# A change to a kernel

A Trainium2 kernel in raw Bass. Each change is traced through the code before it is run; then its result is given, and at the end why.

## The inputs

From the reference program:

~~~python
kernel_name = 'mk_adaln_ffn_d2_seqx_r8_0a114b'
~~~

The reference program's inputs, by name, type and shape:

~~~text
x: float32 [32, 32, 256]
cond_2048: float32 [32, 256]
L0_cond_b: float32 [256]
L0_ffn_attn_norm_w: float32 [256]
L0_ffn_q_w: float32 [2048, 256]
L0_ffn_k_w: float32 [512, 256]
L0_ffn_v_w: float32 [512, 256]
L0_ffn_o_w: float32 [256, 2048]
L0_ffn_q_norm_w: float32 [128]
L0_ffn_k_norm_w: float32 [128]
L0_ffn_ffn_norm_w: float32 [256]
L0_ffn_gate_w: float32 [8, 256]
L0_ffn_wg: float32 [8, 176, 256]
L0_ffn_wu: float32 [8, 176, 256]
L0_ffn_wd: float32 [8, 256, 176]
L1_cond_ada_w: float32 [256, 1536]
L1_cond_ada_b: float32 [1536]
L1_cond_qkv_w: float32 [256, 6144]
L1_cond_qkv_b: float32 [6144]
L1_cond_out_w: float32 [2048, 256]
L1_cond_out_b: float32 [256]
L1_cond_ffn_w1: float32 [256, 1024]
L1_cond_ffn_b1: float32 [1024]
L1_cond_ffn_w2: float32 [1024, 256]
L1_cond_ffn_b2: float32 [256]
L1_ffn_A: float32 [8, 64, 256]
L1_ffn_B: float32 [8, 256, 64]
L1_ffn_Wr: float32 [8, 256]
L1_ffn_br: float32 [8]
~~~

## The kernel

This version passes the check below. Parts that the changes do not touch are left out, as marked.

~~~python
from contextlib import ExitStack
import numpy as np
import concourse.bass as bass
from concourse import mybir
ALU = mybir.AluOpType
ACT = mybir.ActivationFunctionType
F32 = mybir.dt.float32
U32 = mybir.dt.uint32
F32R = mybir.dt.float32r
AX_X = mybir.AxisListType.X
P = 128
D = 256
DH = 128
DK = D // P
BATCH, SEQ = 32, 32
TOK = BATCH * SEQ
TILES = TOK // P
BT = P // SEQ
HQ, HKV = 16, 4
REP = HQ // HKV
BANK = 512
CHUNKS = TOK // BANK
CB = BANK // SEQ
CT = BANK // P
QKV0 = 2 * HKV * DH + HQ * DH
NPROJ = QKV0 // BANK
NE, INTER = 8, 176
EI = NE * INTER
MI = EI // P
GROUPS = HQ // 4
MLP = 4 * D
MM = MLP // P
RANK = 64
ER = NE * RANK
MR = ER // P
# ... lines 36 to 38 left out
WSLOTS = 6
RAWS = 4
STREAM = 3 * D
SS = 3
# ... lines 43 to 55 left out
def build_program(nc, x_tok, x_T, cond_T, cols, consts, rope_w, w_qkv0, w_o0, w_gate0, w_moe, w_ada,
                  w_attn1, w_ffn1, w_lora, w_r, out):
    with ExitStack() as ctx:
# ... lines 59 to 71 left out
        act_hi = sb("act_hi", [P, DK, TOK], F32R)
        act_lo = sb("act_lo", [P, DK, TOK], F32R)
# ... lines 74 to 82 left out
        bd = sb("bd", [P, 2, 16, BT, SEQ])
# ... lines 84 to 97 left out
        rt = sb("rt", [P, 10, TILES, NE])
        ridx = sb("ridx", [P, TILES, 8], U32)
        bst = sb("bst", [P, TILES, 8])
        ps = ctx.enter_context(nc.psum_tensor("ps", [P, 8, BANK], F32))
        comb_dram = nc.dram_tensor("comb_dram", [2, NE, TOK], F32, kind="Internal").ap()
        def c_(name, k=0, n=1):
            return col[:, COLS[name][0] + k:COLS[name][0] + k + n]
        def k_(name):
            return cst[:, CONSTS[name][0]:CONSTS[name][1]]
        ident = k_("ident")
# ... lines 108 to 112 left out
        hn = yT[:].rearrange("p m n -> p (m n)").rearrange("p (t n) -> p t n", t=TILES)
        attnT4 = attnT.rearrange("p (h b q) -> p h b q", h=HQ, b=BT)
        ropew = sm_e[:].rearrange("p h k -> p (h k)").rearrange("p (i d) -> p i d", i=4)
        wada = bd[:].rearrange("p r a b c -> p (r a b c)")[:, 0:DK * 6 * D].rearrange("p (m n) -> p m n", m=DK)
# ... lines 117 to 123 left out
        NQK = QKV0 - BANK
        NR = 5
        PAIR = 2
# ... lines 127 to 132 left out
        odd = scratch[:, 2 * SEQ + 4:2 * SEQ + 6]
        block_mask = scratch[:, 3 * SEQ:5 * SEQ].rearrange("p (s l) -> p s l", s=PAIR)
        raw_, qr, kn, r2, qkT, v0_ = carve([NR * BANK, NQK, BANK, BANK, NQK, 2 * BANK])
# ... lines 136 to 142 stand in the diff
        cb = cb_.rearrange("p (r n) -> p r n", r=3)
        qT1, kT1 = carve([4 * BANK, 4 * BANK])
        v1_ = work[:, 8 * BANK:16 * BANK]
# ... lines 146 to 154 left out
        cb1 = work[:, 0:4 * TOK].rearrange("p (r n) -> p r n", r=MR)
        h1 = bd[:].rearrange("p r a b c -> p (r a b c)").rearrange("p (r n) -> p r n", n=BANK)
        selT = work[:, 4 * TOK + 6 * BANK:5 * TOK + 6 * BANK]
# ... lines 158 to 195 left out
        s_combT_ready = sem("combT_ready")
        s_hm_ready = sem("hm_ready")
        s_hm_used = sem("hm_used")
        s_slice_lo = sem("slice_lo")
# ... lines 200 to 204 left out
        s_slice_hi = sem("slice_hi")
# ... lines 206 to 208 left out
        s_h2_hi = sem("h2_hi")
# ... lines 210 to 214 left out
        s_ada_mm = sem("ada_mm")
        s_bd_zero = sem("bd_zero")
# ... lines 217 to 232 left out
        s_s0 = sem("s0")
        s_qkT_in_psum = sem("qkT_in_psum")
        s_qkT_copied = sem("qkT_copied")
        s_pv0_copied = sem("pv0_copied")
        s_s0_shifted = sem("s0_shifted")
        s_e0 = sem("e0")
        s_hid_attn = sem("hid_attn")
        s_gsh = sem("gsh")
        s_gexp = sem("gexp")
        s_combT_psum = sem("combT_psum")
        s_moe_g = sem("moe_g")
        s_hu_ready = sem("hu_ready")
        s_sg_ready = sem("sg_ready")
        s_moe_u = sem("moe_u")
# ... lines 247 to 264 left out
        s_dve_chain = sem("dve_chain")
# ... lines 266 to 268 left out
        s_hm32 = sem("hm32")
# ... lines 270 to 276 left out
        s_hnT = sem("hnT")
        s_h2_f32 = sem("h2_f32")
        s_h2_ready = sem("h2_ready")
        s_hn_ready = sem("hn_ready")
        s_glog = sem("glog")
        s_comb = sem("comb")
# ... lines 283 to 300 left out
        QK = NPROJ - 1
        ORDER = (QK - 1, *range(QK - 1), QK)
        QK_BANK = (2, 3, 0, 1, 2)
        Y_FIRST, Y_REST = slice(0, 2), slice(2, TILES)
# ... lines 305 to 310 left out
        NM = CHUNKS * MI
        NF = CHUNKS * MM
        NL = CHUNKS * MR
        HD = DH // 2
        MOE = ([(m, c) for c in range(CHUNKS) for m in range(SS)]
               + [(m, c) for m in range(SS, MI - SS) for c in range(CHUNKS)]
# ... lines 317 to 322 stand in the diff
        def down_turn(f):
            return UNIT[f - SS, CHUNKS - 1] + 3
        Z_BEHIND = (4, 6, 8, 10)
# ... lines 326 to 338 left out
        def parts_of(n, f):
            if MI <= n < MI + MM:
                slot = SLICE_SLOT[f // 2]
                return tuple(w[:, slot, f % 2, :].rearrange("p (a b) -> p a b", b=P) for w in (w_hi, w_lo))
            return strm_hi[:, f % SS], strm_lo[:, f % SS]
        def conv_out(q, b, tiles):
# ... lines 345 to 347 left out
            dst = hid[rows].rearrange("p t (e s i c) -> p s c e i t", e=4, s=PAIR, c=2)
# ... lines 349 to 357 left out
        def _(sp):
# ... lines 359 to 374 left out
            def spread(dst, layer, m, width, done_sem, s=slice(0, TOK)):
                lo, at = m * P, 0
# ... lines 377 to 385 left out
                for e, at, n in parts:
                    sp.dma_start(dst[at:at + n, :], comb_dram[layer, e:e + 1, s].broadcast_to([n, s.stop - s.start])).then_inc(done_sem, 16)
# ... lines 388 to 421 left out
            for f in range(SS, MM + MR - 1):
                sp.wait_ge(s_slice_lo, MI + f - SS + 1)
                src = w_ffn1[f] if f < MM else w_lora[f - MM]
                sp.dma_start(raw_t[:, f % SS, 0:2 * D], src).then_inc(ld_slice[f % SS], 16)
            for c in range(CHUNKS):
                s = slice(c * BANK, (c + 1) * BANK)
                sp.wait_ge(s_selT_ready, c + 1)
                sp.dma_start(comb_dram[1, :, s], selT[0:NE, s]).then_inc(st_comb, 16)
# ... lines 430 to 438 left out
        def _(pool):
            G = nc.gpsimd
            done = [0]
            def link(ins):
                done[0] += 1
                ins.then_inc(s_pool_chain, 1)
                pool.wait_ge(s_pool_chain, done[0])
            def inv_root(dst, src, n, scale, eps, done_sem):
                link(G.tensor_scalar(dst, src, scale, eps, ALU.mult, ALU.add))
                G.tensor_tensor(dst, dst, half[:, 0:n], ALU.pow).then_inc(done_sem, 1)
# ... lines 449 to 452 left out
            def slice_lo(n, f, parts, last=True):
                pool.wait_ge(s_slice_hi, n + 1)
                hi, lo = parts_of(n, f)
                ins = G.tensor_tensor(flat(lo[:, 0:parts, :]), raw_t[:, f % SS, 0:parts * P],
                                      flat(f32(hi[:, 0:parts, :])), ALU.subtract)
                if last:
                    ins.then_inc(s_slice_lo, 1)
            link(G.memset(half[:], -0.5))
            pool.wait_ge(s_toep, BT)
            for i in range(NPROJ):
                piece_lo(i, raw0(i), i)
            def stats0(t):
                pool.wait_ge(s_squares, (4 * QK + 1) * t + 1)
                inv_root(stat[:, 8 + t:9 + t], stat[:, t:t + 1], 1, 1.0 / D, 1e-6, s_yrstd)
                r = stat[:, 8 + t:9 + t]
                pool.wait_ge(s_yrstd, t + 1)
                for a, n in ((0, HKV), (HKV, HQ)):
                    pool.wait_ge(s_squares, (4 * QK + 1) * t + 1 + HKV if a == 0 else (4 * QK + 1) * (t + 1))
                    if t >= 2:
                        pool.wait_ge(s_s0_taken, t - 1)
                        pool.wait_ge(s_roped, QK * (t - 1))
                    dst = nrt[:, t % 2, a:a + n]
                    link(G.tensor_scalar(dst, ssq[:, t % 2, a:a + n], r, r, ALU.mult, ALU.mult))
                    link(G.tensor_scalar(dst, dst, 1.0 / DH, 1e-6, ALU.mult, ALU.add))
                    link(G.tensor_tensor(dst, dst, half[:, 0:n], ALU.pow))
                    G.tensor_scalar(nrm[:, t % 2, a:a + n], dst, r, 1.0 if a == 0 else DH ** -0.5,
                                    ALU.mult, ALU.mult).then_inc(s_nrm_ready, 1)
# ... lines 480 to 492 stand in the diff
                G.tensor_tensor(act_lo[:, :, s], h2[:, :, s], f32(act_hi[:, :, s]),
                                ALU.subtract).then_inc(s_h2_ready, 1)
            def up_lo(f):
                slice_lo(f, f, 4)
            def down_part_lo(f):
# ... lines 498 to 516 stand in the diff
                    if n == down_turn(f):
                        down_part_lo(f)
                if n in PIECE_TURNS:
                    i = PIECE_TURNS.index(n)
                    piece_lo(NPROJ + i, raw_p[:, i % RAWS, :], i)
            def mod_lo(n, t, src, done_sem):
                pool.wait_ge(s_mod_hi, n + 1)
                G.tensor_tensor(act_lo[:, :, t * P:(t + 1) * P], src.rearrange("p (m n) -> p m n", m=DK),
                                f32(act_hi[:, :, t * P:(t + 1) * P]), ALU.subtract).then_inc(done_sem, 1)
            def rstd_ln(t):
# ... lines 527 to 531 left out
                link(G.tensor_scalar(r, bst[:, t, 7:8], 1.0, 1e-6, ALU.mult, ALU.add))
                link(G.tensor_tensor(r, r, half[:, 0:1], ALU.pow))
                G.tensor_scalar(stat[:, t:t + 1], bst[:, t, 6:7], r, -1.0, ALU.mult, ALU.mult).then_inc(s_lrstd, 1)
# ... lines 535 to 559 left out
            G.tensor_tensor(flat(strm_lo[:, MM % SS, 2:4, :]), raw_t[:, 0, 2 * D:3 * D],
                            flat(f32(strm_hi[:, MM % SS, 2:4, :])), ALU.subtract).then_inc(s_slice_lo, 1)
# ... lines 562 to 564 left out
        def _(act):
            A = nc.scalar.activation
            squares = [0]
            def square(src, n, total):
                if squares[0] >= 3:
                    act.wait_ge(s_squares, squares[0] - 2)
                A(junk[:, squares[0] % 3, 0:n], src, ACT.Square, accum_out=total).then_inc(s_squares, 1)
                squares[0] += 1
            def piece_hi(i, raw_slot, slot):
                act.wait_ge(ld_piece[raw_slot], 16 * ((i - NPROJ) // RAWS + 2))
                A(flat(w_hi[:, slot]), raw_p[:, raw_slot, :], ACT.Copy).then_inc(s_piece_hi, 1)
            def slice_hi(n, f, parts, last=True):
                uses = f // SS + 1 if n < MI else (MI - 1 - f % SS) // SS + 1 + f // SS + 1
                act.wait_ge(ld_slice[f % SS], 16 * uses)
                ins = A(flat(parts_of(n, f)[0][:, 0:parts, :]), raw_t[:, f % SS, 0:parts * P], ACT.Copy)
                if last:
                    ins.then_inc(s_slice_hi, 1)
            def down_part_hi(f):
                A(down_hi[:, f % SS, :], raw_t[:, f % SS, 2 * D:3 * D], ACT.Copy).then_inc(s_down_hi, 1)
# ... lines 584 to 587 left out
            act.dma_start(shifts[SEQ * (BT - 1):P, 0:run - SEQ], flat_w(BT - 1, run - SEQ)).then_inc(ld_shifts, 16)
            edge_w = bass.AP(tensor=cols.tensor, offset=cols.offset + (P - 1) * NCOLS + COLS["convw"][0] + SEQ,
                             ap=[[1, SEQ], [1, SEQ]])
            act.dma_start(shifts[SEQ * (BT - 1):P, run - SEQ:run], edge_w).then_inc(ld_shifts, 16)
            def piece0_hi(i):
                act.wait_ge(ld_piece[i] if i < RAWS else ld_late[i - RAWS], 16)
                A(flat(w_hi[:, i]), raw0(i), ACT.Copy).then_inc(s_piece_hi, 1)
            def take_conv(tiles):
                for q in range(PAIR):
                    for b in range(BT):
                        A(*conv_out(q, b, tiles), ACT.Copy).then_inc(s_y_act, 1)
            def take_y(t):
                act.wait_ge(s_ytok_T, t + 1)
                for m in range(DK):
                    A(act_hi[:, m, t * P:(t + 1) * P], ps[:, Y_BANK, m * P:(m + 1) * P], ACT.Copy,
                      scale=c_("anw", m)).then_inc(s_yhi, 1)
            def square_y(t):
                square(hid[:, t, :], D, stat[:, t:t + 1])
            def exp0(t):
                act.wait_ge(s_s0_shifted, t + 1)
                A(sm_e[:], sm_s[:], ACT.Exp).then_inc(s_e0, 1)
            def take_proj(t, k):
# ... lines 610 to 612 left out
                if k == NPROJ - 1:
# ... lines 614 to 616 left out
                    A(v0[:, t % 2, :], src, ACT.Copy, scale=stat[:, 8 + t:9 + t]).then_inc(s_v0_ready, 1)
# ... lines 618 to 620 left out
                if t >= 1:
                    act.wait_ge(s_roped, QK * (t - 1) + k if k else QK * t)
                A(raw[:, k, :], src, ACT.Copy).then_inc(s_raw_ready, 1)
                if k == 0 and t >= 1:
                    exp0(t - 1)
# ... lines 626 to 642 stand in the diff
            def norm_h(t):
                act.wait_ge(s_frstd, t + 1)
# ... lines 645 to 655 stand in the diff
                for b in range(BT):
                    act.wait_ge(s_pv0, BT * t + b + 1)
                    A(attnT4[:, :, b, :], ps[:, 4 + b, :].rearrange("p (h q) -> p h q", h=HQ),
                      ACT.Copy).then_inc(s_pv0_copied, 1)
# ... lines 660 to 664 left out
            take_y(0)
            square_y(0)
# ... lines 667 to 669 left out
            for s in range(TILES + 1):
                if s < TILES:
                    take_proj(s, 0)
                if s == TILES:
                    square_h(EARLY - 1)
# ... lines 675 to 684 stand in the diff
                        take_proj(s, k)
                if 1 <= s < TILES:
                    take_pv0(s - 1)
                if s < TILES:
                    for k in range(3, NPROJ):
                        take_proj(s, k)
                    take_qkT(s)
                if 2 <= s < TILES:
# ... lines 693 to 706 stand in the diff
                    act.wait_ge(s_hm_used, n - 1)
                A(hid_hi[:, n % 2, :], hm[:, n % 3, :], ACT.Copy).then_inc(s_hm_hi, 1)
            def gate(n):
# ... lines 710 to 733 stand in the diff
                        slice_hi(f, f, 4)
                    if n == down_turn(f):
                        act.wait_ge(s_hm_used, n - 2)
                        down_part_hi(f)
# ... lines 738 to 740 left out
            def apply1(t):
# ... lines 742 to 744 left out
                A(z[:, t % 2, :], xres[:, t, :], ACT.Identity, scale=stat[:, 32 + t:33 + t],
# ... lines 746 to 748 left out
            hidden_hi(NM - 1)
            def take_x1(t):
                act.wait_ge(s_zT, t + 1)
                src = ps[:, 6 + t % 2, 0:D].rearrange("p (m n) -> p m n", m=DK)
                A(xT[:, :, t * P:(t + 1) * P], src, ACT.Copy).then_inc(s_xT1_copied, 1)
            def mod_hi(n, t, src):
                act.wait_ge(s_mod, n + 1)
                A(act_hi[:, :, t * P:(t + 1) * P], src.rearrange("p (m n) -> p m n", m=DK),
                  ACT.Copy).then_inc(s_mod_hi, 1)
            def take_x2(t):
                act.wait_ge(s_x2T, t + 1)
                A(x2s_at(t), ps[:, (2 if t < CT else 4) + t % 2, 0:D], ACT.Copy).then_inc(s_x2s_copied, 1)
            def mod2_hi(t):
                mod_hi(TILES + t, t, mt2[:, t % 4, :])
            def take_proj1(u):
                j = UNITS[u][0]
                for k in range(12):
# ... lines 766 to 779 left out
                    if k < 8:
                        if k == 0 and u >= 1:
                            act.wait_ge(s_s1, u)
                        dst, b = (qT1, "bq") if k < 4 else (kT1, "bk")
                        h = k % 4
                        A(dst[:, h * BANK:(h + 1) * BANK], src, ACT.Identity,
                          bias=c_(b, 4 * j + h)).then_inc(s_q1_copied, 1)
                    else:
                        if k == 8 and u >= 2:
                            act.wait_ge(s_pv1, 4 * (u - 1))
                        A(v1[:, u % 2, k - 8, :], src, ACT.Copy).then_inc(s_q1_copied, 1)
# ... lines 791 to 810 left out
            def last_piece():
                i = NP1 - 1
                used_sem, count = piece_free(i)
# ... lines 814 to 816 left out
            for u in range(U):
# ... lines 818 to 832 left out
                for i in TAKEN[u]:
                    used_sem, count = piece_free(i) if i >= WSLOTS else (s_hm_used, NM)
# ... lines 835 to 911 left out
        def _(dve):
# ... lines 913 to 931 left out
            for r in range(4):
# ... lines 933 to 935 left out
                dst = toep[:, i].rearrange("p i m s l -> p (i m) s l")
# ... lines 937 to 942 left out
            def y_lo(t):
                dve.wait_ge(s_yhi, DK * (t + 1))
                s = slice(t * P, (t + 1) * P)
                for m in range(DK):
                    V.scalar_tensor_tensor(act_lo[:, m, s], ps[:, Y_BANK, m * P:(m + 1) * P], c_("anw", m),
                                           f32(act_hi[:, m, s]), ALU.mult, ALU.subtract).then_inc(s_ylo, 1)
# ... lines 949 to 953 left out
            for i in range(4):
                V.tensor_tensor(tables[:, i, :], k_("cos" if i % 2 == 0 else "sin"), ropew[:, i, :],
                                ALU.mult).then_inc(s_tables_ready, 1)
            dve.wait_ge(s_tables_ready, 4)
            V.tensor_copy(ident_r[:], ident).then_inc(s_mask_ready, 1)
            V.tensor_copy(causal_r[:], k_("causal")).then_inc(s_mask_ready, 1)
            def rope(t):
                for k in range(QK):
                    m = QK * t + k
                    at = (k + 1) % QK
                    dve.wait_ge(s_raw_ready, QK * t + at + 1)
                    src = raw[:, at, :]
                    i = 0
                    if k == 0 and t >= 1:
                        dve.wait_ge(s_qkT_in_psum, QK * t)
# ... lines 969 to 977 left out
                    halves = "p h (x d) -> p h x d"
# ... lines 979 to 988 left out
            def softmax0_tail(t):
                softmax_ratio(s_e0, t + 1)
                if t >= 1:
                    dve.wait_ge(s_pv0, BT * t)
                V.transpose(flat(pT[:]), flat(sm_e[:])).then_inc(s_bd0, 1)
            def softmax1_tail(u):
# ... lines 995 to 997 left out
                for b in range(BT):
                    rows = slice(SEQ * b, SEQ * (b + 1))
                    V.transpose(bd[rows, u % 2, :, b, :], sm_e[rows]).then_inc(s_bd1, 1)
            def softmax0_head(t):
                dve.wait_ge(s_nrm_ready, 2 * t + 2)
                dve.wait_ge(s_s0, t + 1)
                V.tensor_tensor(sm_s[:], ps[:, 4, :].rearrange("p (h k) -> p h k", h=HQ),
                                over(nrm[:, t % 2, HKV:HKV + HQ], SEQ), ALU.mult).then_inc(s_s0_taken, 1)
                dve.wait_ge(s_s0_taken, t + 1)
                link(V.tensor_reduce(sm_m[:], sm_s[:], AX_X, ALU.max))
                V.tensor_tensor(sm_s[:], sm_s[:], over(sm_m[:], SEQ), ALU.subtract).then_inc(s_s0_shifted, 1)
# ... lines 1009 to 1015 stand in the diff
                dve.wait_ge(s_squares, (4 * QK + 1) * t + 1)
                V.tensor_tensor(hid[:, t, :], ps[:, 7, 0:D], hid[:, t, :], ALU.add).then_inc(s_hid_attn, 1)
            for s in range(TILES):
# ... lines 1019 to 1022 left out
                if s == 0:
                    dve.wait_ge(s_ada_mm, 1)
                    V.tensor_tensor(ada[:], ps[:, 4, 0:NADA * BATCH].rearrange("p (n b) -> p n b", n=NADA),
                                    over(c_("adab", 0, NADA), BATCH), ALU.add).then_inc(s_ada_ready, 1)
                    dve.wait_ge(s_ada_ready, 1)
                    for i in (DK, 4 * DK):
                        link(V.tensor_scalar(ada[:, i:i + DK, :], ada[:, i:i + DK, :], 1.0, None, ALU.add))
                if s < TILES - 1:
                    y_lo(s + 1)
# ... lines 1032 to 1042 stand in the diff
                    link(V.tensor_tensor(rt[:, 0, g], logits, rep(bias, g.stop - g.start), ALU.add))
                    src = rt[:, 0, g]
                link(V.tensor_reduce(bst[:, g, 0], src, AX_X, ALU.max))
                return V.tensor_tensor(rt[:, 1, g], src, over(bst[:, g, 0], NE), ALU.subtract)
            def probs_value(g):
                link(V.tensor_reduce(bst[:, g, 1], rt[:, 2, g], AX_X, ALU.add))
                link(V.reciprocal(bst[:, g, 2], bst[:, g, 1]))
                link(V.tensor_tensor(rt[:, 3, g], rt[:, 2, g], over(bst[:, g, 2], NE), ALU.mult))
                for t in range(g.start, g.stop):
                    ins = V.max(rt[:, 4, t, :], rt[:, 3, t, :])
                link(ins)
            def probs_index(g):
                for t in range(g.start, g.stop):
                    ins = V.max_index(ridx[:, t, :], rt[:, 4, t, :], rt[:, 3, t, :])
                link(ins)
# ... lines 1058 to 1069 stand in the diff
                link(V.reciprocal(bst[:, g, 4], bst[:, g, 3]))
                link(V.tensor_tensor(rt[:, 6, g], rt[:, 4, g], over(bst[:, g, 4], NE), ALU.mult))
                link(one_hot(rt[:, 7, g], 0, g))
                link(one_hot(rt[:, 8, g], 1, g))
# ... lines 1074 to 1080 stand in the diff
                dve.wait_ge(s_hu_ready, n + 1)
                if m < SS and c == 1:
                    dve.wait_ge(ld_cb_second[m], 32)
                else:
                    dve.wait_ge(ld_cb[m % SS], 32 * (m // SS + 1))
                if n >= 3:
                    dve.wait_ge(s_hm_ready, n - 2)
                V.tensor_tensor(hm[:, n % 3, :], hu[:, n % 2, :], cb[:, m % SS, c * BANK:(c + 1) * BANK],
                                ALU.mult).then_inc(s_hm32, 1)
            def weigh_lo(n):
                dve.wait_ge(s_hm_hi, n + 1)
                V.tensor_tensor(hid_lo[:, n % 2, :], hm[:, n % 3, :], f32(hid_hi[:, n % 2, :]),
                                ALU.subtract).then_inc(s_hm_ready, 1)
            def weigh(n):
                weigh_hi(n)
                weigh_lo(n)
            def residual1(a):
                c = 2 * a // CT
                dve.wait_ge(s_hm_used, (UNIT[MI - 1, 0] + 1, NM)[c])
# ... lines 1100 to 1106 left out
            def ln_apply(dst, src, t, r, done_sem):
                V.tensor_scalar(dst, src, bst[:, t, 6:7], stat[:, r + t:r + t + 1], ALU.subtract,
                                ALU.mult).then_inc(done_sem, 1)
            def modulate(src, n, t, dst, ring, scale, shift, done_sem):
                four = "p (m b l) -> p m b l"
                b4 = slice(BT * t, BT * (t + 1))
                m4 = dst.rearrange(four, m=DK, b=BT)
                if t >= ring:
                    dve.wait_ge(done_sem, t - ring + 1)
                link(V.tensor_tensor(m4, src.rearrange(four, m=DK, b=BT),
                                     over(ada[:, scale * DK:(scale + 1) * DK, b4], SEQ), ALU.mult))
                V.tensor_tensor(m4, m4, over(ada[:, shift * DK:(shift + 1) * DK, b4], SEQ), ALU.add).then_inc(s_mod, 1)
            def ln1_stats(t):
                dve.wait_ge(s_x1_ready, t // 2 + 1)
                ln_stats(xres[:, t, :], t, s_lnst)
# ... lines 1122 to 1140 stand in the diff
                        dve.wait_ge(ld_xtok, 16)
                    t2 = slice(2 * n - 8, 2 * n - 6)
                    V.tensor_tensor(xres[:, t2, :], xres[:, t2, :], hid[:, t2, :], ALU.add).then_inc(s_xh, 1)
                if n == NM - 2:
# ... lines 1145 to 1147 left out
                if n == NM - 1:
                    residual1(1)
                    ln1_stats(2)
                weigh_lo(n)
# ... lines 1152 to 1176 left out
            def add_out(u):
                j, c = UNITS[u]
                dve.wait_ge(s_out1, 4 * (u + 1))
                for m in range(DK):
                    dst, src = yT[:, m, c * BANK:(c + 1) * BANK], ps[:, 6 + m, :]
                    if j == 0:
                        ins = V.tensor_copy(dst, src)
                    else:
                        ins = V.tensor_tensor(dst, src, dst, ALU.add)
                    ins.then_inc(s_acc1, 1)
# ... lines 1187 to 1311 left out
        def _(pe):
# ... lines 1313 to 1315 left out
            def split_mm(dst, terms, start=True, stop=True, **flags):
                for i, (ah, al, bh, bl) in enumerate(terms):
                    mm(dst, ah, bh, start=start and i == 0, stop=False, **flags)
                    mm(dst, ah, bl, start=False, stop=False, **flags)
                    last = mm(dst, al, bh, start=False, stop=stop and i == len(terms) - 1, **flags)
                return last
# ... lines 1322 to 1324 left out
            for m in range(DK):
                for g in range(PAIR):
                    for r in range(2):
                        at = r * BANK // 2
                        for q in range(2 * PAIR):
                            c, s = divmod(q, PAIR)
                            pick = ident.rearrange("p (g s i c) -> p g s c i", g=PAIR, s=PAIR, c=2)[:, g, s, c]
                            dst = ps[SEQ * q:SEQ * (q + 1), 4 + PAIR * m + g, at:at + BANK // 2]
# ... lines 1333 to 1347 left out
            def conv_taken(rounds):
                pe.wait_ge(s_y_act, PAIR * BT * rounds)
                pe.wait_ge(s_y_dve, PAIR * BT * rounds)
            def keep_warm(n, bank, at=0):
                for _ in range(n):
                    nc.tensor.transpose(ps[:, bank, at:at + P], ident, ident)
            def turn_y(t):
                conv_taken(1 if t < Y_FIRST.stop else 2)
                if t >= 1:
                    pe.wait_ge(s_qkT_copied, QK * (t - 1) + 2)
# ... lines 1358 to 1360 left out
            def proj(t, ks):
                for k in ks:
# ... lines 1363 to 1366 left out
                    if k >= 4:
                        pe.wait_ge(s_squares, (4 * QK + 1) * t + 1 + 4 * (k - 3))
# ... lines 1369 to 1371 left out
            def turn_qk(t, ks):
                for k in ks:
                    f = QK * t + k
                    pe.wait_ge(s_roped, f + 1)
                    if k < 3:
                        pe.wait_ge(s_squares, (4 * QK + 1) * t + 1 + 4 * (k + 3))
                    elif k == 3:
                        pe.wait_ge(s_v0_ready, t + 1)
                    else:
                        pe.wait_ge(s_qkT_copied, QK * t + 1)
                    for h in range(4):
                        last = nc.tensor.transpose(ps[:, QK_BANK[k], h * DH:(h + 1) * DH],
                                                   qr[:, k * BANK + h * DH:k * BANK + (h + 1) * DH], ident)
                    last.then_inc(s_qkT_in_psum, 1)
            def scores0(t):
# ... lines 1387 to 1389 left out
                if t >= 1:
                    pe.wait_ge(s_s0_taken, t)
                    pe.wait_ge(s_pv0_copied, BT * t)
                mm(ps[:, 4, :].rearrange("p (h k) -> p h k", h=HQ), ident_r[:], rep(causal_r[:], HQ),
                   start=True, stop=False, **flags)
                pe.wait_ge(s_qkT_copied, QK * (t + 1))
                for h in range(HQ):
                    for b in range(BT):
                        q = h * P + b * SEQ
                        k = HQ * P + (h // REP) * P + b * SEQ
                        last = mm(ps[b * SEQ:(b + 1) * SEQ, 4, h * SEQ:(h + 1) * SEQ], qkT[:, q:q + SEQ],
                                  qkT[:, k:k + SEQ], start=False, stop=True, **flags)
                last.then_inc(s_s0, 1)
# ... lines 1403 to 1408 stand in the diff
                    for b in range(BT):
                        rows = slice(SEQ * b, SEQ * (b + 1))
                        last = mm(ps[:, 4 + b, j * P:(j + 1) * P], v0[rows, t % 2, j * DH:(j + 1) * DH],
                                  pT[rows, REP * j:REP * (j + 1), :].rearrange("p h q -> p (h q)"),
# ... lines 1413 to 1439 stand in the diff
                last.then_inc(s_glog, 1)
            turn_y(0)
            for s in range(TILES + 1):
                if s < TILES:
                    proj(s, range(NPROJ - 2 if s >= 1 else NPROJ))
                if s == 0:
# ... lines 1446 to 1448 left out
                        for m in range(DK):
                            last = mm(ps[:, 4, n * BATCH:(n + 1) * BATCH], wada[:, m, n * P:(n + 1) * P], cond[:, m, :],
                                      start=(m == 0), stop=(m == DK - 1))
# ... lines 1452 to 1475 stand in the diff
                if s < TILES:
                    if s == 0:
                        turn_qk(0, range(QK - 1))
# ... lines 1479 to 1508 stand in the diff
                if c == 0:
                    pe.wait_ge(s_down_lo, m + 1)
                elif m == 0:
                    pe.wait_ge(s_combT_ready, CHUNKS)
                for t in range(CT):
                    last = split_mm(ps[:, 2 * c + t // 2, (t % 2) * D:(t % 2 + 1) * D],
                                    [(hid_hi[:, n % 2, t * P:(t + 1) * P], hid_lo[:, n % 2, t * P:(t + 1) * P],
                                      down_hi[:, m % SS, :], down_lo[:, m % SS, :])],
                                    start=(m == 0 and t % 2 == 0), stop=(m == MI - 1), skip_group_check=True)
                last.then_inc(s_hm_used, 1)
            def turn_z(t):
# ... lines 1520 to 1522 left out
                    pe.wait_ge(s_xT1_copied, t - 1)
                for m in range(DK):
                    nc.tensor.transpose(ps[:, 4 + t % 2, m * P:(m + 1) * P], z[:, t % 2, m * P:(m + 1) * P], ident)
# ... lines 1526 to 1542 stand in the diff
                    turn_z(1)
            def proj1(u):
                j, c = UNITS[u]
                s = slice(c * BANK, (c + 1) * BANK)
                pe.wait_ge(s_xn1_ready, CT * (c + 1))
                for k in range(12):
# ... lines 1549 to 1567 left out
                    split_mm(ps[:, n % 2, :], terms).then_inc(s_proj1, 1)
# ... lines 1569 to 1582 left out
            def pv1(u, h):
                n = 4 * u + h
                if h == 0:
                    pe.wait_ge(s_q1_copied, 12 * (u + 1))
                    pe.wait_ge(s_bd1, BT * (u + 1))
# ... lines 1588 to 1658 left out
            def ffn_down(n):
# ... lines 1660 to 1665 left out
                hi, lo = parts_of(MI + m, m)
# ... lines 1667 to 1745 left out
            def lora_up(n):
# ... lines 1747 to 1755 left out
                f, part = (MM, DK) if m == MR - 1 else (MM + m, 0)
# ... lines 1757 to 1789 left out
        np.tile(causal, (BT, 1)), np.tile(np.arange(NE), (P, 1))], axis=1).astype(np.float32)
# ... lines 1791 to 1838 left out
~~~

## The check

Each version is built for the chip and then run in the instruction-level simulator with its race detector on. The run must end, and the outputs must be finite and agree with the reference within bounds. A version can fail by a data race, a semaphore race, a deadlock, NaN or inf, wrong values, a read of memory that it has not written, or a refusal by the build. The simulator fills memory that was never written with NaN and refuses most reads of bytes that still belong to an earlier tile.

## Change 1, to the kernel above

~~~diff
--- before.py
+++ after.py
@@ -136,7 +136,7 @@
         raw = raw_.rearrange("p (r n) -> p r n", r=NR)
         v0 = v0_.rearrange("p (r n) -> p r n", r=2)
         h2_, cmbT, sg_, hu_, hm_, cb_ = carve([DK * TOK, TOK, 2 * BANK, 2 * BANK, 3 * BANK, 3 * TOK])
-        h2 = h2_.rearrange("p (m n) -> p m n", m=DK)
+        h2 = bd[:].rearrange("p r a b c -> p (r a b c)")[:, 0:DK * TOK].rearrange("p (m n) -> p m n", m=DK)
         hu = hu_.rearrange("p (r n) -> p r n", r=2)
         sg = sg_.rearrange("p (r n) -> p r n", r=2)
         hm = hm_.rearrange("p (r n) -> p r n", r=3)
@@ -317,6 +317,11 @@
                + [(m, c) for c in range(CHUNKS) for m in range(MI - SS, MI)])
         UNIT = {mc: n for n, mc in enumerate(MOE)}
         EARLY = TILES - 1
+        COMB_BANK = (6, 3)
+        H_BANK = (5, 5, 5, 5, 5, 6, 2, 2)
+        ROUTED = (slice(0, CT), slice(CT, EARLY), slice(EARLY, TILES))
+        def up_banks(n):
+            return ((0, 1), (2, 4))[n] if n < 2 else (4 + 2 * (n % 2), 5 + 2 * (n % 2))
         PIECE_TURNS = (9, 11, 13, 15)
         def up_turn(f):
             return UNIT[f - SS, CHUNKS - 1] + 1
@@ -480,13 +485,6 @@
             def rstd_h(t):
                 pool.wait_ge(s_hsq, t + 1)
                 inv_root(stat[:, 24 + t:25 + t], stat[:, 16 + t:17 + t], 1, 1.0 / D, 1e-6, s_frstd)
-            for t in range(TILES):
-                stats0(t)
-                if t >= 2:
-                    rstd_h(t - 2)
-                if t == 0:
-                    pool.wait_ge(s_ada_mm, 1)
-                    G.memset(bd[:], 0.0).then_inc(s_bd_zero, 1)
             def h2_lo(t):
                 s = slice(t * P, (t + 1) * P)
                 pool.wait_ge(s_h2_hi, t + 1)
@@ -498,19 +496,27 @@
                 pool.wait_ge(s_down_hi, f + 1)
                 G.tensor_tensor(down_lo[:, f % SS, :], raw_t[:, f % SS, 2 * D:3 * D], f32(down_hi[:, f % SS, :]),
                                 ALU.subtract).then_inc(s_down_lo, 1)
+            for t in range(TILES):
+                stats0(t)
+                if t >= 2:
+                    rstd_h(t - 2)
+                if t >= CT:
+                    h2_lo(t - CT)
+                    if t < CT + SS:
+                        up_lo(t - CT)
             rstd_h(EARLY - 1)
-            h2_lo(0)
-            h2_lo(1)
-            up_lo(0)
+            h2_lo(4)
+            h2_lo(5)
             down_part_lo(0)
-            for t in range(2, EARLY):
-                h2_lo(t)
-            for f in range(1, SS):
-                up_lo(f)
-                down_part_lo(f)
+            h2_lo(6)
+            down_part_lo(1)
+            down_part_lo(2)
             rstd_h(EARLY)
             h2_lo(EARLY)
             for n in range(NM):
+                if n == SS + CT:
+                    pool.wait_ge(s_glog, TILES)
+                    G.memset(bd[:], 0.0).then_inc(s_bd_zero, 1)
                 for f in range(SS, MI):
                     if n == up_turn(f):
                         up_lo(f)
@@ -626,17 +632,6 @@
                 at = 4 * k
                 for h in range(4):
                     square(src[:, h * DH:(h + 1) * DH], DH, ssq[:, t % 2, at + h:at + h + 1])
-            def take_qkT(t):
-                if t >= 1:
-                    act.wait_ge(s_s0, t)
-                for k in range(QK):
-                    f = QK * t + k
-                    act.wait_ge(s_qkT_in_psum, f + 1)
-                    A(qkT[:, k * BANK:(k + 1) * BANK], ps[:, QK_BANK[k], :], ACT.Copy).then_inc(s_qkT_copied, 1)
-                    if k == 3 and t + 1 < TILES:
-                        take_y(t + 1)
-                if t + 1 < TILES:
-                    square_y(t + 1)
             def square_h(t):
                 act.wait_ge(s_hid_attn, t + 1)
                 A(hn[:, t, :], hid[:, t, :], ACT.Square, accum_out=stat[:, 16 + t:17 + t]).then_inc(s_hsq, 1)
@@ -645,11 +640,34 @@
                 A(hn[:, t, :], hid[:, t, :], ACT.Copy, scale=stat[:, 24 + t:25 + t]).then_inc(s_hn_ready, 1)
             def h2_hi(t):
                 s = slice(t * P, (t + 1) * P)
-                act.wait_ge(s_h2_f32, t + 1)
+                act.wait_ge(s_h2_f32, t - CT + 1)
                 A(act_hi[:, :, s], h2[:, :, s], ACT.Copy).then_inc(s_h2_hi, 1)
-            def route_exp(g, count):
+            def take_h(t):
+                s = slice(t * P, (t + 1) * P)
+                act.wait_ge(s_hnT, t + 1)
+                for dst in (h2, act_hi):
+                    for m in range(DK):
+                        ins = A(dst[:, m, s], ps[:, H_BANK[t], m * P:(m + 1) * P], ACT.Copy, scale=c_("fnw", m))
+                ins.then_inc(s_h2_hi, 1)
+            def route_exp(i):
+                g, count = ROUTED[i], i + 1
                 act.wait_ge(s_gsh, count)
                 A(rt[:, 2, g], rt[:, 1, g], ACT.Exp).then_inc(s_gexp, 1)
+            def take_qkT(t):
+                if t >= 1:
+                    act.wait_ge(s_s0, t)
+                for k in range(QK):
+                    f = QK * t + k
+                    act.wait_ge(s_qkT_in_psum, f + 1)
+                    A(qkT[:, k * BANK:(k + 1) * BANK], ps[:, QK_BANK[k], :], ACT.Copy).then_inc(s_qkT_copied, 1)
+                    if k == 0 and t >= CT:
+                        take_h(t - CT)
+                    if k == 2 and CT <= t < CT + SS:
+                        slice_hi(t - CT, t - CT, 4)
+                    if k == 3 and t + 1 < TILES:
+                        take_y(t + 1)
+                if t + 1 < TILES:
+                    square_y(t + 1)
             def take_pv0(t):
                 if t >= 1:
                     act.wait_ge(s_o0_head, HQ * t)
@@ -675,10 +693,9 @@
                     norm_h(EARLY - 2)
                     exp0(s - 1)
                     norm_h(EARLY - 1)
-                    h2_hi(0)
-                    h2_hi(1)
+                    h2_hi(4)
+                    h2_hi(5)
                     act.wait_ge(s_proj0, NPROJ * TILES)
-                    slice_hi(0, 0, 4)
                     down_part_hi(0)
                 if s < TILES:
                     for k in range(1, 3):
@@ -693,14 +710,10 @@
                     square_h(s - 2)
                 if 3 <= s < TILES:
                     norm_h(s - 3)
-            h2_hi(2)
+            h2_hi(6)
+            route_exp(0)
             take_pv0(TILES - 1)
-            for t in range(3, EARLY):
-                h2_hi(t)
-            route_exp(slice(0, EARLY), 1)
-            for f in range(1, SS):
-                slice_hi(f, f, 4)
-                down_part_hi(f)
+            route_exp(1)
             def hidden_hi(n):
                 act.wait_ge(s_hm32, n + 1)
                 if n >= 2:
@@ -710,24 +723,29 @@
                 act.wait_ge(s_moe_g, n + 1)
                 if n >= 2:
                     act.wait_ge(s_hu_ready, n - 1)
-                A(sg[:, n % 2, :], ps[:, 4 + 2 * (n % 2), :], ACT.Silu).then_inc(s_sg_ready, 1)
+                A(sg[:, n % 2, :], ps[:, up_banks(n)[0], :], ACT.Silu).then_inc(s_sg_ready, 1)
             def take_combT(c):
                 act.wait_ge(s_combT_psum, CT * (c + 1))
-                A(cmbT[0:NE, c * BANK:(c + 1) * BANK], ps[0:NE, 2 + c, :], ACT.Copy).then_inc(s_combT_ready, 1)
+                A(cmbT[0:NE, c * BANK:(c + 1) * BANK], ps[0:NE, COMB_BANK[c], :], ACT.Copy).then_inc(s_combT_ready, 1)
+            gate(0)
+            gate(1)
+            down_part_hi(1)
+            down_part_hi(2)
+            take_combT(0)
             square_h(EARLY)
-            take_combT(0)
-            gate(0)
+            gate(2)
+            hidden_hi(0)
             norm_h(EARLY)
-            gate(1)
+            hidden_hi(1)
             h2_hi(EARLY)
-            route_exp(slice(EARLY, TILES), 2)
-            gate(2)
-            for n in range(1, NM):
-                if n >= 3:
-                    gate(n)
-                if n == 3:
+            hidden_hi(2)
+            route_exp(2)
+            for n in range(3, NM):
+                gate(n)
+                if n == 4:
                     take_combT(1)
-                hidden_hi(n - 1)
+                if n >= 4:
+                    hidden_hi(n - 1)
                 for f in range(SS, MI):
                     if n == up_turn(f):
                         act.wait_ge(s_moe_u, n)
@@ -1009,7 +1027,7 @@
             def to_h2(t):
                 dve.wait_ge(s_hnT, t + 1)
                 s = slice(t * P, (t + 1) * P)
-                V.tensor_tensor(h2[:, :, s], ps[:, t % 3, 0:D].rearrange("p (m n) -> p m n", m=DK),
+                V.tensor_tensor(h2[:, :, s], ps[:, H_BANK[t], 0:D].rearrange("p (m n) -> p m n", m=DK),
                                 over(c_("fnw", 0, DK), P), ALU.mult).then_inc(s_h2_f32, 1)
             def add_h(t):
                 dve.wait_ge(s_o0_head, HQ * (t + 1))
@@ -1032,11 +1050,10 @@
                 if s >= 1:
                     add_h(s - 1)
             softmax0_head(TILES - 1)
-            to_h2(0)
-            to_h2(1)
+            to_h2(4)
+            to_h2(5)
             softmax0_tail(TILES - 1)
-            for t in range(2, EARLY):
-                to_h2(t)
+            to_h2(6)
             def shifted(logits, bias, g=slice(0, TILES)):
                 src = logits
                 if bias is not None:
@@ -1058,12 +1075,16 @@
                 link(V.tensor_copy(rt[:, 5, g], ridx[:, g]))
             def one_hot(dst, k, g=slice(0, TILES)):
                 return V.tensor_tensor(dst, rep(k_("iota"), g.stop - g.start), over(rt[:, 5, g, k], NE), ALU.is_equal)
-            def route0(g, count):
+            def route_shift(i):
+                g = ROUTED[i]
                 dve.wait_ge(s_glog, g.stop)
                 src = ps[:, 3, g.start * NE:g.stop * NE].rearrange("p (t e) -> p t e", e=NE)
                 shifted(src, None, g).then_inc(s_gsh, 1)
-                dve.wait_ge(s_gexp, count)
-                probs_value(g)
+            def route_probs(i):
+                dve.wait_ge(s_gexp, i + 1)
+                probs_value(ROUTED[i])
+            def route_pick(i):
+                g = ROUTED[i]
                 probs_index(g)
                 link(V.tensor_tensor(bst[:, g, 3], rt[:, 4, g, 0], rt[:, 4, g, 1], ALU.add))
                 link(V.tensor_scalar(bst[:, g, 3], bst[:, g, 3], 1e-9, None, ALU.add))
@@ -1074,7 +1095,20 @@
                 link(V.tensor_tensor(rt[:, 7, g], rt[:, 7, g], over(rt[:, 6, g, 0], NE), ALU.mult))
                 link(V.tensor_tensor(rt[:, 8, g], rt[:, 8, g], over(rt[:, 6, g, 1], NE), ALU.mult))
                 V.tensor_tensor(rt[:, 9, g], rt[:, 7, g], rt[:, 8, g], ALU.add).then_inc(s_comb, 1)
-            route0(slice(0, EARLY), 1)
+            def gated_up(n):
+                dve.wait_ge(s_sg_ready, n + 1)
+                dve.wait_ge(s_moe_u, n + 1)
+                if n >= 2:
+                    dve.wait_ge(s_hm32, n - 1)
+                V.tensor_tensor(hu[:, n % 2, :], sg[:, n % 2, :], ps[:, up_banks(n)[1], :], ALU.mult).then_inc(s_hu_ready, 1)
+            route_shift(0)
+            route_probs(0)
+            route_shift(1)
+            route_pick(0)
+            gated_up(0)
+            gated_up(1)
+            route_probs(1)
+            route_pick(1)
             add_h(EARLY)
             def weigh_hi(n):
                 m, c = MOE[n]
@@ -1122,19 +1156,18 @@
             def ln1_modulate(t):
                 dve.wait_ge(s_zT, t + 1)
                 modulate(ps[:, 4 + t % 2, 0:D], t, t, mt[:, t % 2, :], 2, 1, 0, s_xn1_ready)
-            for n in range(NM):
-                dve.wait_ge(s_sg_ready, n + 1)
-                dve.wait_ge(s_moe_u, n + 1)
-                if n >= 2:
-                    dve.wait_ge(s_hm32, n - 1)
-                V.tensor_tensor(hu[:, n % 2, :], sg[:, n % 2, :], ps[:, 5 + 2 * (n % 2), :], ALU.mult).then_inc(s_hu_ready, 1)
-                if n == 0:
-                    to_h2(EARLY)
-                if n == 1:
-                    route0(slice(EARLY, TILES), 2)
-                    weigh(0)
-                if n < 1:
-                    continue
+            weigh_hi(0)
+            weigh_hi(1)
+            weigh_lo(0)
+            gated_up(2)
+            to_h2(EARLY)
+            weigh_lo(1)
+            weigh(2)
+            route_shift(2)
+            route_probs(2)
+            route_pick(2)
+            for n in range(3, NM):
+                gated_up(n)
                 weigh_hi(n)
                 if 4 <= n < 4 + CT:
                     if n == 4:
@@ -1403,6 +1436,10 @@
             def pv0(t):
                 pe.wait_ge(s_v0_ready, t + 1)
                 pe.wait_ge(s_bd0, t + 1)
+                if t >= CT:
+                    pe.wait_ge(s_h2_hi, t - CT + 1)
+                if t == TILES - 1:
+                    pe.wait_ge(s_h2_f32, 2)
                 if t >= 1:
                     pe.wait_ge(s_hid_attn, t)
                 for j in range(HKV):
@@ -1413,27 +1450,70 @@
                                   start=True, stop=True)
                         if j == HKV - 1:
                             last.then_inc(s_pv0, 1)
+            def turn_h(t):
+                pe.wait_ge(s_hn_ready, t + 1)
+                if 1 <= t <= CT:
+                    pe.wait_ge(s_h2_hi, t)
+                if t == EARLY:
+                    pe.wait_ge(s_sg_ready, 2)
+                for m in range(DK):
+                    last = nc.tensor.transpose(ps[:, H_BANK[t], m * P:(m + 1) * P], hn[:, t, m * P:(m + 1) * P], ident)
+                last.then_inc(s_hnT, 1)
+            def halves(slice_parts, part, s):
+                hi, lo = slice_parts
+                return [(hi[:, part + k, :], lo[:, part + k, :], act_hi[:, k, s], act_lo[:, k, s]) for k in range(DK)]
+            def moe_up(n):
+                m, c = MOE[n]
+                s = slice(c * BANK, (c + 1) * BANK)
+                if c == 0:
+                    pe.wait_ge(s_slice_lo, m + 1)
+                if m == 0:
+                    pe.wait_ge(s_h2_ready, CT * (c + 1))
+                if n == 1:
+                    pe.wait_ge(s_h2_f32, 3)
+                if n == 2:
+                    pe.wait_ge(s_hu_ready, 2)
+                if n == 3:
+                    pe.wait_ge(s_combT_ready, 1)
+                if n >= 4:
+                    pe.wait_ge(s_sg_ready, n - 1)
+                g, u = up_banks(n)
+                split_mm(ps[:, g, :], halves(parts_of(m, m), 0, s)).then_inc(s_moe_g, 1)
+                if n == 1:
+                    pe.wait_ge(s_pv0_copied, BT * (TILES - 1) + 1)
+                if n == 3:
+                    pe.wait_ge(s_hid_attn, TILES)
+                if n >= 4:
+                    pe.wait_ge(s_hu_ready, n - 1)
+                if n == 4:
+                    turn_comb(1)
+                split_mm(ps[:, u, :], halves(parts_of(m, m), DK, s)).then_inc(s_moe_u, 1)
+            def turn_comb(c):
+                pe.wait_ge(s_comb, (1, len(ROUTED))[c])
+                for t in range(CT):
+                    nc.tensor.transpose(ps[0:NE, COMB_BANK[c], t * P:(t + 1) * P], rt[:, 9, c * CT + t, :],
+                                        ident).then_inc(s_combT_psum, 1)
             TURNS = ((0,), (1, 2), (3,), ())
             def oproj(t):
                 pe.wait_ge(s_pv0_copied, BT * (t + 1))
                 for h in range(HQ):
                     mm(ps[:, 7, 0:D], attnT[:, h * P:(h + 1) * P], wo0[:, h, :], start=(h == 0),
                        stop=(h == HQ - 1)).then_inc(s_o0_head, 1)
+                    if h == 1 and t + 1 >= CT and t + 1 < TILES:
+                        turn_h(t + 1 - CT)
+                    if t == TILES - 1 and h == 6:
+                        turn_comb(0)
                     if t + 1 < TILES and h % REP == REP - 1:
                         turn_qk(t + 1, TURNS[h // REP])
                         if h // REP == 2 and t + 2 < TILES:
                             turn_y(t + 2)
                     if t + 1 < TILES and h == HQ - 3:
                         turn_qk(t + 1, (QK - 1,))
-            def turn_h(t):
-                pe.wait_ge(s_hn_ready, t + 1)
-                if t >= 3:
-                    pe.wait_ge(s_h2_f32, t - 2)
-                for m in range(DK):
-                    last = nc.tensor.transpose(ps[:, t % 3, m * P:(m + 1) * P], hn[:, t, m * P:(m + 1) * P], ident)
-                last.then_inc(s_hnT, 1)
             def logits0(t):
-                pe.wait_ge(s_h2_f32, t + 1)
+                if t < CT:
+                    pe.wait_ge(s_h2_hi, t + 1)
+                else:
+                    pe.wait_ge(s_h2_f32, t - CT + 1)
                 for m in range(DK):
                     last = mm(ps[:, 3, t * NE:(t + 1) * NE], h2[:, m, tokens(t)], gate_w[:, m, :],
                               start=(m == 0), stop=(m == DK - 1))
@@ -1452,24 +1532,21 @@
                     last.then_inc(s_ada_mm, 1)
                 if s == TILES:
                     pe.wait_ge(ld_small, 48)
-                    for t in range(3):
-                        turn_h(t)
-                    keep_warm(16, 5)
-                    for t in range(3, 5):
-                        turn_h(t)
-                    for t in range(2):
+                    turn_h(4)
+                    turn_h(5)
+                    for t in range(CT):
                         logits0(t)
-                    keep_warm(8, 5)
+                    moe_up(0)
+                    turn_h(6)
+                    logits0(4)
+                    logits0(5)
                 if s >= 1:
                     if s == 1:
                         pe.wait_ge(ld_o0, 16)
                     pv0(s - 1)
                     if s == TILES:
-                        logits0(2)
-                        for t in range(5, EARLY):
-                            turn_h(t)
-                        for t in range(3, EARLY):
-                            logits0(t)
+                        logits0(6)
+                        moe_up(1)
                     if s < TILES:
                         proj(s, (NPROJ - 2, NPROJ - 1))
                     oproj(s - 1)
@@ -1479,30 +1556,6 @@
                         turn_y(1)
                         turn_qk(0, (QK - 1,))
                     scores0(s)
-            def halves(slice_parts, part, s):
-                hi, lo = slice_parts
-                return [(hi[:, part + k, :], lo[:, part + k, :], act_hi[:, k, s], act_lo[:, k, s]) for k in range(DK)]
-            def moe_up(n):
-                m, c = MOE[n]
-                s = slice(c * BANK, (c + 1) * BANK)
-                if c == 0:
-                    pe.wait_ge(s_slice_lo, m + 1)
-                if m == 0:
-                    pe.wait_ge(s_h2_ready, CT * (c + 1))
-                if n >= 2:
-                    pe.wait_ge(s_sg_ready, n - 1)
-                split_mm(ps[:, 4 + 2 * (n % 2), :], halves(parts_of(m, m), 0, s)).then_inc(s_moe_g, 1)
-                if n == 1:
-                    turn_h(EARLY)
-                    pe.wait_ge(s_hid_attn, TILES)
-                if n >= 2:
-                    pe.wait_ge(s_hu_ready, n - 1)
-                split_mm(ps[:, 5 + 2 * (n % 2), :], halves(parts_of(m, m), DK, s)).then_inc(s_moe_u, 1)
-            def turn_comb(c):
-                pe.wait_ge(s_comb, c + 1)
-                for t in range(CT):
-                    nc.tensor.transpose(ps[0:NE, 2 + c, t * P:(t + 1) * P], rt[:, 9, c * CT + t, :],
-                                        ident).then_inc(s_combT_psum, 1)
             def moe_down(n):
                 m, c = MOE[n]
                 pe.wait_ge(s_hm_ready, n + 1)
@@ -1526,17 +1579,18 @@
                 for m in range(DK):
                     last = nc.tensor.transpose(ps[:, 6 + t % 2, m * P:(m + 1) * P], xres[:, t, m * P:(m + 1) * P], ident)
                 last.then_inc(s_zT, 1)
-            turn_comb(0)
-            for n in range(NM + 2):
+            moe_up(2)
+            moe_down(0)
+            turn_h(EARLY)
+            moe_down(1)
+            logits0(EARLY)
+            moe_up(3)
+            moe_down(2)
+            moe_up(4)
+            for n in range(5, NM + 2):
                 if n < NM:
                     moe_up(n)
-                if n == 1:
-                    logits0(EARLY)
-                if n == 3:
-                    turn_comb(1)
-                    moe_down(0)
-                if n >= 3:
-                    moe_down(n - 2)
+                moe_down(n - 2)
                 if n == NM:
                     pe.wait_ge(s_hu_ready, NM)
                     turn_z(0)
~~~

### Trace

1. The diff, hunk by hunk.
- `h2` moves from the work carve to the first 2048 floats of `bd`.
- New tables are `COMB_BANK=(6,3)`, `H_BANK=(5,5,5,5,5,6,2,2)`, `ROUTED` (tiles 0-3, 4-6, 7) and `up_banks`.
- Pool: `h2_lo(0..3)` and `up_lo(0..2)` move into the stats loop. The `bd` memset moves to n==7, behind `s_glog`.
- ACT: new `take_h` (PSUM to `h2` and `act_hi`), `slice_hi(0..2)` inside `take_qkT`, three `route_exp` calls, reordered gates.
- DVE: `to_h2` only for tiles 4-7, routing split into shift/probs/pick, new `gated_up`, a hand-written head of the MoE loop.
- PE: `turn_h` in `oproj`, new waits in `pv0` and `moe_up`, `moe_up(0)` and `moe_up(1)` before `oproj(7)`, `turn_comb(0)` inside `oproj(7)`.

Constants: TILES=8, CT=4, EARLY=7, QK=5, NPROJ=6, MI=11, NM=22; `bd` holds 4096 floats per partition.

2. Does `h2` in `bd` overwrite `wada` while it is live? `wada` covers floats 0..3071. Its reads are the ada matmuls of s==0. The first write is `take_h(0)`, behind `act.wait_ge(s_hnT, t + 1)`. That transpose is issued on PE after the ada matmuls, and the Trainium skill's tensor engine page states that matmuls complete in program order. No overlap in time.

3. Is the memset late enough? The readers of `h2` are `logits0` on PE, `h2_hi` on ACT and `h2_lo` on Pool. At n==7 Pool waits for `s_glog` 8, which covers PE. `h2_lo(7)` had already waited for `s_h2_hi` 8, which covers ACT, and its own completion reaches Pool before the memset: `moe_up(3)` waits for `s_h2_ready` 8 and raises `s_moe_u` 4, for which ACT waits before the `slice_hi(3)` that Pool's `up_lo(3)` waits for. `logits0(7)` needs no Pool step with n≥7, so there is no cycle. The waiters on `s_bd_zero` are in omitted lines.

4. `s_h2_f32` is now raised only by tiles 4, 5, 6, 7, to 1..4. `h2_hi(t)` and `logits0(t>=4)` wait for `t - CT + 1`, `pv0(7)` for 2, `moe_up(1)` for 3. `s_h2_hi` goes 1..4 from `take_h(0..3)`, then 5..8 from `h2_hi(4..7)`; `h2_lo(t)` waits for t+1. All counts agree.

5. Bank 5, first trip: `oproj(3)` waits for `s_pv0_copied` 16, then at h==1 `turn_h(0)` writes bank 5. It needs `s_hn_ready` 1, given by `norm_h(0)` at ACT s=3. ACT's `take_qkT(4)` takes it after k==0. `pv0(4)` waits for `s_h2_hi` 1 before writing bank 5. Middle trips: `turn_h(1..4)` wait for `s_h2_hi` t. At s==8, tiles 4 and 5 fill banks 5 and 6, and `pv0(7)` waits for `s_h2_f32` 2, so both were read.

6. Can Pool stall there? At t=4 it runs `stats0(4)`, `rstd_h(2)`, `h2_lo(0)`, `up_lo(0)`. These need `square_h(2)`, `take_h(0)` and `slice_hi(0)`, all in ACT's s=4 trip, which needs nothing from `stats0(5)`. At t=7, `h2_lo(3)` needs `take_qkT(7)`, likewise earlier. `slice_hi` left the shelter of `s_proj0`; the declaration of `strm_hi` and the loads behind `ld_slice` are omitted, so aliasing there cannot be judged.

7. `act_hi`/`act_lo` reuse: tile t-4 is overwritten after its projection, since `s_hnT` comes from a later PE instruction. `take_h` is a Copy with a [P,1] scale from PSUM to SBUF, legal on ACT. Both destinations use the same `fnw` column.

8. MoE banks. `moe_up(0)` uses 0 and 1, free since `scores0(7)` waited for every qkT copy. `moe_up(1)` uses 2 (waits for `s_h2_f32` 3) and 4 (waits for `s_pv0_copied` 29, the b=0 copy). `turn_h(7)` reuses bank 2 after `s_sg_ready` 2. `moe_up(2)` uses 4 and 5 after `s_hu_ready` 2. `moe_up(3)` uses 6 after `s_combT_ready` 1 and 7 after `s_hid_attn` 8. `moe_up(4)` waits for `s_sg_ready` 3 and `s_hu_ready` 3. `moe_down(3)` enters banks 2 and 3 after `s_combT_ready` 2. These are closed by bank.

9. Does the head deadlock? PE `turn_comb(0)` needs `route_pick(0)`, which follows `route_shift(1)` on DVE, needing `s_glog` 7 from before `oproj(7)`. `turn_h(7)` needs `norm_h(7)`, after `hidden_hi(0)`, after `weigh_hi(0)`, after the combine rows. `turn_comb(1)` needs `route_exp(2)`, after `hidden_hi(2)`, whose `s_hm_used` 1 is `moe_down(0)`. No cycle appears in printed lines. The MoE buffers over `qr`, `qkT` and `v0` are written only after `scores0(7)` and `pv0(7)`, through `s_moe_g` or `s_combT_psum`.

10. Bank 3, logits. Formerly one read covered tiles 0-6 after `s_glog` 7. Now `route_shift(0)` has only `dve.wait_ge(s_glog, g.stop)` with 4, then reads `ps[:, 3, 0:32]` in a `tensor_reduce` and a subtract. PE continues with `moe_up(0)`, `turn_h(6)`, `logits0(4)`, `logits0(5)`, `pv0(7)`, `logits0(6)`, and the logits write bank 3 at columns 32..55 on all 128 partitions. Does anything keep them apart?

11. DVE's `to_h2(6)` waits for `s_hnT` 7, so `route_shift(0)` follows `turn_h(6)`. `logits0(4)` and `logits0(5)` follow the same transpose and wait only for `s_h2_f32` 1 and 2, already given. `logits0(6)` waits for `s_h2_f32` 3, raised by the DVE instruction directly before `route_shift(0)`. Its other shields are `pv0`'s waits, none of which covers `s_gsh`. Neither side waits for the other, so a PE write and a DVE read of one bank and quadrant are unordered.

12. Do disjoint columns excuse this? The Trainium skill's PSUM page says that TensorE writing and VectorE reading one bank × quadrant collide even at disjoint columns, and that guarding must be by bank. The later pairs are closed: `logits0(7)` waits for `s_h2_f32` 4, after both earlier shifts, and `turn_comb(1)` waits for `s_comb` 3. The exposed reads are short, and `pv0(7)` probably delays `logits0(6)`, so a check by bytes or by actual overlap could miss it.

13. Weighing: counts, the `bd` move and the deadlock chains close. The one open fault is bank 3, `route_shift(0)` against `logits0(4..6)`, possible by ordering rather than certain in time. The expected failure is a PSUM bank race there. The remaining doubt is how coarsely the detector looks.

Verdict before the run: it fails with a data race (chance of passing: 43 in 100).

### Result

The version failed with a data race.

~~~text
PsumBankConflict: PSUM bank conflict (core 0): DVE READ(ps) and the earlier PE WRITE(ps) both use PSUM bank 3, partitions 0-31, and nothing orders them: the earlier instruction is PE instruction #1430 and engine DVE is only synchronized with PE instructions through #1426.
Prior Instruction I-5332 :  PE Matmult out=[dt.float32@ps_set+1576:[[4096, 128], [1, 8]]] in=[dt.float32@gate_w_set+8:[[16, 128], [1, 8]], dt.float32@bd_set+1664:[[4096, 128], [1, 128]]] start_tensor_calc=False stop_tensor_calc=True tile_size=(128, 128) tile_position=(0, 0)  update:S[glog]++1
Current Instruction I-2793 : DVE TensorReduce wait:S[glog]>=4 out=[dt.float32@bst_set:[[64, 128], [8, 4]]] in=[dt.float32@ps_set+1536:[[4096, 128], [8, 4], [1, 8]]] op=AluOpType.max axis=AxisListType.X  update:S[dve_chain]++1
~~~

## Trying a fix

Steps 10 and 11 found it: I-2793, the `TensorReduce` of `route_shift(0)` with `S[glog]>=4`, reads bank 3 while I-5332, writing columns 40 to 47 in `logits0(5)`, is unordered. Bank 3's next writers must wait for `s_gsh` 1, after `pv0(7)`, so that shift overlaps other work.

~~~diff
--- before.py
+++ after.py
@@ -1539,6 +1539,4 @@
                     moe_up(0)
                     turn_h(6)
-                    logits0(4)
-                    logits0(5)
                 if s >= 1:
                     if s == 1:
@@ -1546,5 +1544,7 @@
                     pv0(s - 1)
                     if s == TILES:
-                        logits0(6)
+                        pe.wait_ge(s_gsh, 1)
+                        for t in range(CT, EARLY):
+                            logits0(t)
                         moe_up(1)
                     if s < TILES:
~~~

`s_gsh` reaches 1 after both bank 3 reads of `route_shift(0)`, so the three later logits follow them. That shift needs only `s_glog` 4 and `turn_h(6)`, both earlier on PE, so no cycle arises. `logits0(7)` is already behind `route_shift(1)`, and `turn_comb(1)` is behind both later shifts. The main risk is a second fault that the first hid, perhaps the early `slice_hi` over buffers whose declarations are left out. A pass is more likely than not. Chance of passing: 73 in 100.

The patched version passed the check.

The pass confirms that bank 3's order is now complete: `logits0(4)` to `logits0(6)` all follow both reads of `route_shift(0)`; it was not run on a chip. The patch cures the fault. It gives up issuing `logits0(4)` and `logits0(5)` before `pv0(7)`, and PE now waits for the shift before `moe_up(1)`. Making `route_shift(0)` wait for `s_glog` 7 would also order them, at the price of its early start. The pass also shows that the forecast's feared second fault did not appear in this check.

## Why change 1 failed

The deciding rule, from the Trainium skill's PSUM page, is that two engines may not use one bank × quadrant at once, even at disjoint columns.

Before the change, `route0(slice(0, EARLY), 1)` read only after `s_glog` 7, so no early logits group was outstanding. `logits0(7)` followed `to_h2(EARLY)`, which DVE runs after that read.

On a chip an actual overlap raises `PSUM_COLLISION` and can corrupt the read. `logits0(6)` is released by the `to_h2(6)` just before the read, so the hazard is real, though how often they would overlap is not run.

The trace in hindsight. The verdict before the run was right. Steps 10 and 11 decided it, and step 12 supplied the bank rule. The result settles step 12's doubt that "a check by bytes or by actual overlap could miss it": the checker reported missing order by bank, at disjoint columns. The reported pair is with `logits0(5)`; the equally unguarded `logits0(6)` is not in the message, and the patch covers it too. Step 6 left the aliasing of `strm_hi` open and step 3 the waiters on `s_bd_zero`, both on left-out lines; the patched version keeps both changes and passed.

To carry over. When one PSUM read over several accumulated groups is split into earlier partial reads, check that every access by another engine to the same bank × quadrant is either ordered before the read, by a wait that counts it, or waits for the read, even where the columns are disjoint.
